# A change to a kernel

A Trainium2 kernel in raw Bass. Each change is traced through the code before it is run; then its result is given, and at the end why.

## The inputs

From the reference program:

~~~python
kernel_name = 'mk_decoder_postln_d1_seqx_r2_d1cd95'
~~~

The reference program's inputs, by name, type and shape:

~~~text
x: float32 [4, 1024, 512]
ctx_1024: float32 [4, 1024, 512]
L0_attn_wq: float32 [512, 1024]
L0_attn_wk: float32 [512, 1024]
L0_attn_wv: float32 [512, 1024]
L0_attn_wo: float32 [1024, 512]
L0_attn_rel_emb: float32 [32, 16]
L0_xattn_Wq: float32 [512, 512]
L0_xattn_bq: float32 [512]
L0_xattn_Wk: float32 [512, 512]
L0_xattn_bk: float32 [512]
L0_xattn_Wv: float32 [512, 512]
L0_xattn_bv: float32 [512]
L0_xattn_Er: float32 [1024, 32]
L0_ffn_Wg: float32 [512, 16]
L0_ffn_bg: float32 [16]
L0_ffn_w1: float32 [16, 512, 512]
L0_ffn_b1: float32 [16, 1]
L0_ffn_w2: float32 [16, 512, 512]
L0_ffn_b2: float32 [16, 1]
L0_ffn_w3: float32 [16, 512, 512]
L0_ffn_b3: float32 [16, 1]
~~~

## The kernel

This version passes the check below. Parts that the changes do not touch are left out, as marked.

~~~python
from contextlib import ExitStack
import numpy as np
import concourse.bass as bass
from concourse import mybir
F32 = mybir.dt.float32
F32R = mybir.dt.float32r
U32 = mybir.dt.uint32
ALU = mybir.AluOpType
ACT = mybir.ActivationFunctionType
AX = mybir.AxisListType
P = 128
S, D = 1024, 512
DC = D // P
ST = S // P
HALF = 512
HEADS = 16
DKV = 64
PAIRS = HEADS // 2
INNER = HEADS * DKV
IC = INNER // P
BUCKETS = 32
LINE = 2 * S
TOEP = 2 * S - P
DH = 32
QUADS = HEADS * DH // P
HPQ = P // DH
TP = 2 * ST
QG = 2 * P
GROUPS = TP // 4
XT = HPQ * ST
XV = QUADS * ST
CHUNKS = [(t, n) for t in range(ST) for n in range(0, P * (t + 1), HALF)]
NCH = len(CHUNKS)
UNITS = [(qd, t, hs) for qd in range(QUADS) for t in range(ST)
         for hs in ([(0, 1, 2, 3)] if t < ST // 2 else [(0, 1), (2, 3)])]
NU = len(UNITS)
FIRST = [sum(len(u[2]) for u in UNITS[:i]) for i in range(NU + 1)]
TURNS = [-(-len(hs) * (t + 1) // 4) for _, t, hs in UNITS]
TURN0 = [sum(TURNS[:i]) for i in range(NU + 1)]
LAST = [max(i for i, u in enumerate(UNITS) if u[:2] == (v // ST, v % ST)) for v in range(XV)]
XSCALE = float(DH) ** -0.5
E, TOPK = 16, 128
EPS = 1e-5
BIG = 3.0e38
EXTRA = 2
WXN = 3 * DC * P + EXTRA
def decoder_layer(nc, x, xT, cT, wqkv, wo, rel, onehot, wx, bv, erT, wg, bg, w1, b1, w2, b2, w3, b3,
                  row_base, ident_in, out):
    B = x.shape[0]
    ROWS = B * E
    with ExitStack() as ctx:
        def dram(name, shape):
            return nc.dram_tensor(name, shape, F32, kind="Internal").ap()
        lines_d = dram("lines_d", [HEADS, LINE])
        rows_d = dram("rows_d", [HEADS, P, LINE])
        skew_d = dram("skew_d", [XV, HPQ * P * S])
        x2_d = dram("x2_d", [B * S, D])
        y_d = dram("y_d", [B * S, D])
        logit_d = dram("logit_d", [B, E, S])
        def sem(name):
            return ctx.enter_context(nc.semaphore(name))
        psum = ctx.enter_context(nc.psum_tensor("psum", [P, 8, HALF], F32))
        SLOT = [psum[:, 0:2, :].rearrange("p a n -> p (a n)"), psum[:, 2:4, :].rearrange("p a n -> p (a n)")]
        PT = [psum[:, 4, :], psum[:, 5, :]]
        OB = [psum[:, 6, :], psum[:, 7, :]]
        TURN = [psum[:, 4, :], psum[:, 5, :], psum[:, 6, :]]
        OSUM = psum[:, 7, 0:2 * P]
        const_loaded = sem("const_loaded")
        line_made = sem("line_made")
        line_copied = sem("line_copied")
        line_stored = sem("line_stored")
        xt_loaded = sem("xt_loaded")
        xr_loaded = sem("xr_loaded")
        wo_loaded = sem("wo_loaded")
        ct_loaded = sem("ct_loaded")
        w_loaded = sem("w_loaded")
        wx_loaded = [sem(f"wx_loaded{i}") for i in range(QUADS)]
        table_loaded = [sem("table_a_loaded"), sem("table_b_loaded")]
        xt_free = sem("xt_free")
        w_free = sem("w_free")
        wx_free = sem("wx_free")
        wo_free = sem("wo_free")
        ct_free = sem("ct_free")
        table_free = [sem("table_a_free"), sem("table_b_free")]
        q_projected = sem("q_projected")
        k_projected = sem("k_projected")
        v_for_act = sem("v_for_act")
        v_for_dve = sem("v_for_dve")
        xq_projected = sem("xq_projected")
        xkv_projected = sem("xkv_projected")
# ... lines 91 to 132 left out
        def sbp(name, shape, dt=F32):
            return ctx.enter_context(nc.sbuf_tensor(name, shape, dt))
        ident = sbp("ident", [P, P])
        wg_sb = sbp("wg_sb", [P, DC, E])
        bg_sb = sbp("bg_sb", [E, 1])
        bias1 = sbp("bias1", [P, E])
        bias2 = sbp("bias2", [P, E])
        bias3 = sbp("bias3", [P, E])
        base_sb = sbp("base_sb", [B * E, 1])
        stats = sbp("stats", [P, ST, 6])
        mv = sbp("mv", [P, ST, 2])
# ... lines 144 to 148 left out
        def sb(name, shape, dt=F32):
            return attn.enter_context(nc.sbuf_tensor(name, shape, dt))
        xt = sb("xt", [P, DC, S])
        xr = sb("xr", [P, ST, D])
        wct = sb("wct", [P, DC * S])
        wo_sb = wct[:, :].rearrange("p (c n) -> p c n", c=IC)
        ct = wct[:, :].rearrange("p (c n) -> p c n", c=DC)
        w_all = sb("w_all", [P, WXN])
        w_sb = w_all[:, 0:3 * DC * P].rearrange("p (a c n) -> p a c n", a=3, c=DC)
        table = [sb("table_a", [P, TOEP]), sb("table_b", [P, TOEP])]
        wx_sb = [w_all[:, :], table[0][:, 0:WXN], table[1][:, 0:WXN], w_all[:, :]]
        wxw = [w[:, 0:3 * DC * P].rearrange("p (a c n) -> p a c n", a=3, c=DC) for w in wx_sb]
        xq = sb("xq", [P, QUADS, S])
# ... lines 162 to 182 left out
        er_sb = sb("er_sb", [P, S])
        bv_sb = sb("bv_sb", [P, D])
        lg = sc[1][0:E, :]
        HEAD = (slice(0, DKV), slice(DKV, P))
        rel_sb = sc[0][0:BUCKETS, 0:HEADS]
        onehot_sb = big[0:BUCKETS, 0:2, :].rearrange("p a n -> p (a n)").rearrange("p (c n) -> p c n", c=4)
        line_sb = big[0:HEADS, 2:4, :].rearrange("p a n -> p (a n)").rearrange("p (c n) -> p c n", c=4)
        block = attn.enter_context(nc.Block())
        def width(t):
            return P * (t + 1)
        def span(u, i):
            w = S if len(UNITS[u][2]) == 2 else HALF
            return slice(w * i, w * i + width(UNITS[u][1]))
        def probs_t(j):
            h, t = j % 2, j // 2
            return pts[:, 2 * (t // 2 % 2) + h, :, P * (t % 2):P * (t % 2) + P]
        SCORES = psum[:, 0:4, :].rearrange("p a n -> p (a n)")
        OT, OTURNED = psum[:, 7, 0:P], psum[:, 7, P:2 * P]
        CONSTS = [(ident[:, :], ident_in), (wg_sb[:, :, :], wg.rearrange("(c p) e -> p c e", p=P)),
                  (bg_sb[:, :], bg.rearrange("(e a) -> e a", a=1)),
                  (bias1[:, :], b1.rearrange("e a -> a e").to_broadcast([P, E])),
                  (bias2[:, :], b2.rearrange("e a -> a e").to_broadcast([P, E])),
                  (bias3[:, :], b3.rearrange("e a -> a e").to_broadcast([P, E])),
                  (base_sb[:, :], row_base), (bv_sb[:, :], bv.rearrange("(a d) -> a d", a=1).to_broadcast([P, D])),
                  (rel_sb, rel), (onehot_sb, onehot.rearrange("b (c n) -> b c n", c=4))] + \
                 [(er_sb[DH * i:DH * i + DH, :], erT) for i in range(HPQ)]
        NCONST = 16 * len(CONSTS)
        @block.sync
        def _(sp):
            with nc.allow_non_contiguous_dma(reason="small constants"):
                for dst, src in CONSTS:
                    sp.dma_start(dst, src).then_inc(const_loaded, 16)
            sp.wait_ge(line_copied, 1)
            sp.dma_start(lines_d, line_sb.rearrange("h c n -> h (c n)")).then_inc(line_stored, 16)
            for free in (xt_free, w_free, *table_free):
                sp.sem_inc(free, 1)
            sp.sem_inc(wo_free, 1)
            with sp.Fori(0, B) as b:
                sp.wait_ge(xt_free, 1)
                sp.sem_inc(xt_free, -1)
                sp.dma_start(xt[:, :, :], xT[bass.ds(b, 1), :, :].rearrange("a p n -> (a p) n")
                             .rearrange("p (c n) -> p c n", c=DC)).then_inc(xt_loaded, 16)
                sp.dma_start(xr[:, :, :], x[bass.ds(b, 1), :, :].rearrange("a (t p) d -> p (a t) d", p=P)
                             ).then_inc(xr_loaded, 16)
                sp.wait_ge(wo_free, 1)
                sp.sem_inc(wo_free, -1)
                sp.dma_start(wo_sb, wo.rearrange("(c p) n -> p c n", p=P)).then_inc(wo_loaded, 16)
                with sp.Fori(0, PAIRS) as hp:
                    sp.wait_ge(w_free, 1)
                    sp.sem_inc(w_free, -1)
                    sp.dma_start(w_all[:, 0:3 * DC * P],
                                 wqkv[bass.ds(hp, 1), :, :].rearrange("a p n -> (a p) n")
                                 ).then_inc(w_loaded, 16)
                    sp.wait_ge(line_stored, 16 * (HEADS + 1))
                    for i in range(2):
                        sp.wait_ge(table_free[i], 1)
                        sp.sem_inc(table_free[i], -1)
                        base = rows_d[bass.ds(2 * hp + i, 1), :, :].rearrange("a p n -> a (p n)")
                        skewed = base[:, P - 1:P - 1 + P * (LINE - 1)].rearrange("a (p n) -> (a p) n", n=LINE - 1)
                        sp.dma_start(table[i][:, :], skewed[:, 0:TOEP]).then_inc(table_loaded[i], 16)
                def load_wx(qd, free):
                    sp.wait_ge(free, 1)
                    sp.sem_inc(free, -1)
                    sp.dma_start(wx_sb[qd], wx[qd]).then_inc(wx_loaded[qd], 16)
                load_wx(0, w_free)
                load_wx(1, table_free[0])
                load_wx(2, table_free[1])
                sp.wait_ge(ct_free, 1)
                sp.sem_inc(ct_free, -1)
                sp.dma_start(ct, cT[bass.ds(b, 1), :, :].rearrange("a p n -> (a p) n")
                             .rearrange("p (c n) -> p c n", c=DC)).then_inc(ct_loaded, 16)
                def load_skewed(u):
                    qd, t, heads = UNITS[u]
                    v, w, nh = qd * ST + t, width(t), len(heads)
                    if u >= 4:
                        sp.wait_ge(max_ready, FIRST[u - 3])
                    sp.wait_ge(rel_stored[v % 3], 16 * (v // 3 + 1))
                    at = skew_d[v, P * w * heads[0] + P - 1:P * w * heads[0] + P]
                    src = bass.AP(tensor=at.tensor, offset=at.offset, ap=[[w - 1, P], [P * w, nh], [1, w]])
                    sp.dma_start(skw[u % 4].rearrange("p (h n) -> p h n", h=nh)[:, :, 0:w], src
                                 ).then_inc(skew_loaded[u % 4], 16)
                for v in range(XV):
# ... lines 265 to 274 left out
                            load_skewed(u)
                for u in range(4, NU):
                    load_skewed(u)
                sp.wait_ge(x2_ready, 1)
                sp.sem_inc(x2_ready, -1)
                for i in range(3):
                    sp.sem_inc(rel_stored[i], -16 * len(range(i, XV, 3)))
                for dst in (x2_d, y_d):
                    sp.dma_start(dst[bass.ds(b * S, S), :].rearrange("(t p) d -> p t d", p=P), xr[:, :, :]
                                 ).then_inc(x2_stored, 16)
                sp.wait_ge(logits_out, 1)
                sp.sem_inc(logits_out, -1)
                sp.dma_start(logit_d[bass.ds(b, 1), :, :].rearrange("a e n -> (a e) n"), lg
                             ).then_inc(x2_stored, 16)
                sp.wait_ge(x2_stored, 48)
                sp.sem_inc(x2_stored, -48)
        @block.gpsimd
        def _(pool):
            with pool.Fori(0, B) as b:
                with pool.Fori(0, PAIRS):
                    for k in range(TP):
                        pool.wait_ge(sums_inverted, k + 1)
                        pool.tensor_scalar(sc[k % 4][:, :], sc[k % 4][:, :], pinv[:, k % 4:k % 4 + 1], 1.0,
                                           ALU.mult, ALU.mult).then_inc(probs_scaled, 1)
                    pool.sem_inc(sums_inverted, -TP)
                def mask_future(u):
                    _, t, heads = UNITS[u]
                    pool.wait_ge(skew_loaded[u % 4], 16 * (u // 4 + 1))
                    near = skw[u % 4].rearrange("p (h n) -> p h n", h=len(heads))[:, :, P * t:P * t + P]
                    pool.affine_select(out=near, in_=near, compare_op=ALU.is_ge, fill=-BIG, base=0,
                                       pattern=[[0, len(heads)], [-1, P]], channel_multiplier=1
                                       ).then_inc(masked, 1)
                def add_output(v):
                    pool.wait_ge(ot_scaled, v + 1)
                    cols = xr[:, v % ST, P * (v // ST):P * (v // ST) + P]
                    pool.tensor_tensor(cols, o_part[:, v % 4, :], cols, ALU.add).then_inc(x_added, 1)
                for u in range(NU + 6):
                    if u < NU:
                        mask_future(u)
                    for v in range(XV):
                        if LAST[v] + 5 == u:
                            add_output(v)
                for i in range(4):
                    pool.sem_inc(skew_loaded[i], -16 * (NU // 4))
        @block.scalar
        def _(act):
            def exp_tile(k, tile, least, total, release=None):
                act.wait_ge(max_ready, k + 1)
                if release is not None:
                    act.sem_inc(release, 1)
                act.activation(tile, tile, ACT.Exp, bias=least, scale=-1.0, accum_out=total
                               ).then_inc(probs_ready, 1)
            def root_of_variance():
                act.wait_ge(var_ready, 1)
                act.sem_inc(var_ready, -1)
                act.activation(root[:, :], veps[:, :], ACT.Sqrt).then_inc(root_ready, 1)
            def even_transposes():
                for t in range(0, ST, 2):
                    act.wait_ge(pt_for_act, t // 2 + 1)
                    act.copy(xt[:, :, P * t:P * t + P], PT[0].rearrange("p (c n) -> p c n", c=DC)
                             ).then_inc(pt_by_act, 1)
                act.sem_inc(pt_for_act, -(ST // 2))
            act.wait_ge(line_made, 1)
            act.copy(line_sb, psum[0:HEADS, 0:4, :]).then_inc(line_copied, 1)
            act.wait_ge(line_stored, 16)
            for h in range(HEADS):
                act.dma_start(rows_d[h], lines_d[h:h + 1, :].to_broadcast([P, LINE])).then_inc(line_stored, 16)
            act.wait_ge(const_loaded, NCONST)
            with act.Fori(0, B):
                def copy_q():
                    act.wait_ge(q_projected, 1)
                    act.sem_inc(q_projected, -1)
                    act.copy(qf[:, :], SLOT[0]).then_inc(q_ready, 1)
                def copy_turned(t, h):
                    j = 2 * t + h
                    act.wait_ge(pt_for_act, j + 1)
                    act.copy(probs_t(j)[:, 0:4, :], TURN[2 * j % 3].rearrange("p (c n) -> p c n", c=4)).then_inc(pt_by_act, 1)
                def store_o(hp, g):
                    act.wait_ge(o_ready, g + 1)
                    act.copy(big[:, bass.ds(hp, 1), QG * g:QG * g + QG].rearrange("p a n -> p (a n)"),
                             OSUM).then_inc(o_free, 1)
                def exponentials(t):
                    for h in range(2):
                        k = 2 * t + h
                        exp_tile(k, sc[k % 4][:, :], nmax[:, k % 4:k % 4 + 1], psums[:, k % 4:k % 4 + 1],
                                 release=slot_read)
                        if t == ST - 1:
                            act.sem_inc(table_free[h], 1)
                def soften(hp, more):
                    exponentials(0)
                    act.wait_ge(v_for_act, 1)
                    act.sem_inc(v_for_act, -1)
                    act.copy(vt[:, 0:4, :], PT[0].rearrange("p (t d) -> p t d", t=4)).then_inc(v_by_act, 1)
                    exponentials(1)
                    copy_turned(0, 0)
                    copy_turned(0, 1)
                    for t in range(2, ST):
# ... lines 372 to 374 left out
                        if t >= 4 and t % 2 == 0:
                            store_o(hp, (t - 4) // 2)
                    store_o(hp, GROUPS - 2)
                    if more:
                        copy_q()
                    copy_turned(ST - 1, 0)
                    copy_turned(ST - 1, 1)
                    store_o(hp, GROUPS - 1)
                    act.sem_inc(max_ready, -TP)
                    act.sem_inc(pt_for_act, -TP)
                    act.sem_inc(o_ready, -GROUPS)
                copy_q()
                with act.Fori(0, PAIRS - 1) as pair:
                    soften(pair, True)
                soften(PAIRS - 1, False)
                root_of_variance()
                even_transposes()
                def copy_xq(qd):
                    act.wait_ge(xq_projected, qd + 1)
                    act.activation(xq[:, qd, :], SLOT[(3 * qd - 2) % 2 if qd else 0], ACT.Identity,
                                   bias=wx_sb[qd][:, WXN - 2:WXN - 1]).then_inc(xq_ready, 1)
                def copy_rel(qd, j):
                    t, n = CHUNKS[j]
                    v, m = qd * ST + t, min(HALF, width(t) - n)
                    act.wait_ge(rel_for_act, NCH * qd + j + 1)
                    if v >= 3:
                        act.wait_ge(rel_stored[v % 3], 16 * (v // 3))
                    act.copy(relb[v % 3][:, 0:2, n:n + m], psum[:, 4:6, 0:m]).then_inc(rel_by_act, 1)
                copy_xq(0)
                for qd in range(QUADS):
# ... lines 405 to 410 left out
                def copy_xturned(u, g):
                    _, t, heads = UNITS[u]
                    m, v = TURN0[u] + g, UNITS[u][0] * ST + t
                    n = P * min(4, len(heads) * (t + 1) - 4 * g)
                    at = P * (heads[0] * (t + 1) + 4 * g)
                    act.wait_ge(pt_for_act, m // 2 + 1)
                    act.copy(ptx[v % 2][:, at:at + n], TURN[m % 3][:, 0:n]).then_inc(pt_by_act, 1)
                def copy_ot(v):
                    act.wait_ge(ot_ready, v + 1)
                    act.copy(ot_sb[:, v % 2, :], OT).then_inc(ot_copied, 1)
                def xexp(u, i):
                    k = FIRST[u] + i
                    exp_tile(k, scx[u % 2][:, span(u, i)], xmax[:, k:k + 1], xsum[:, k:k + 1])
                for i in range(2):
                    act.wait_ge(rel_stored[i], 16 * len(range(i, XV, 3)))
                for u in range(NU + 4):
                    for v in range(XV):
                        if LAST[v] + 3 == u:
                            copy_ot(v)
                    for part in range(2):
# ... lines 431 to 435 left out
                        if u < NU:
                            nh = len(UNITS[u][2]) // 2
                            for i in range(nh * part, nh * part + nh):
                                xexp(u, i)
# ... lines 440 to 445 left out
        def _(dve):
            def done(ins):
                ins.then_inc(dve_self, 1)
                dve.wait_ge(dve_self, 1)
                dve.sem_inc(dve_self, -1)
            def normalize_rows():
                for t in range(ST):
                    ins = dve.bn_aggr(mv[:, t, :], stats[:, t, :])
                done(ins)
                dve.tensor_scalar(veps[:, :], mv[:, :, 1], EPS, None, ALU.add).then_inc(var_ready, 1)
                dve.wait_ge(root_ready, 1)
                dve.sem_inc(root_ready, -1)
                done(dve.reciprocal(inv[:, :], root[:, :]))
                done(dve.tensor_tensor(inv[:, :], inv[:, :], veps[:, :], ALU.mult))
                done(dve.tensor_tensor(root[:, :], root[:, :], inv[:, :], ALU.add))
                done(dve.tensor_scalar(root[:, :], root[:, :], 0.5, None, ALU.mult))
                done(dve.reciprocal(rstd[:, :], root[:, :]))
                for t in range(ST):
                    dve.tensor_scalar(xr[:, t, :], xr[:, t, :], mv[:, t, 0:1], rstd[:, t:t + 1],
                                      ALU.subtract, ALU.mult).then_inc(norm_ready, 1)
            def odd_transposes():
                for t in range(1, ST, 2):
                    dve.wait_ge(pt_for_dve, t // 2 + 1)
                    dve.tensor_copy(xt[:, :, P * t:P * t + P], PT[1].rearrange("p (c n) -> p c n", c=DC)
                                    ).then_inc(pt_by_dve, 1)
                dve.sem_inc(pt_for_dve, -(ST // 2))
            dve.wait_ge(const_loaded, NCONST)
            with dve.Fori(0, B):
                def copy_k():
                    dve.wait_ge(k_projected, 1)
                    dve.sem_inc(k_projected, -1)
                    dve.tensor_copy(kf[:, :], SLOT[1]).then_inc(k_ready, 1)
                def add_bias(t, h):
                    k = 2 * t + h
                    if t == 0:
                        dve.wait_ge(table_loaded[h], 16)
                        dve.sem_inc(table_loaded[h], -16)
                    dve.wait_ge(scores_ready, k + 1)
                    off = P * (ST - 1 - t)
                    dve.tensor_tensor_reduce(sc[k % 4][:, :], SLOT[h], table[h][:, off:off + S], -1.0,
                                             BIG, ALU.add, ALU.min, nmax[:, k % 4:k % 4 + 1]
                                             ).then_inc(max_ready, 1)
                def invert_sum(t, h):
                    k = 2 * t + h
                    dve.wait_ge(probs_ready, k + 1)
                    dve.reciprocal(pinv[:, k % 4:k % 4 + 1], psums[:, k % 4:k % 4 + 1]
                                   ).then_inc(sums_inverted, 1)
                def copy_turned(t, h):
                    j = 2 * t + h
                    dve.wait_ge(pt_for_dve, j + 1)
                    dve.tensor_copy(probs_t(j)[:, 4:8, :], TURN[(2 * j + 1) % 3].rearrange("p (c n) -> p c n", c=4)
                                    ).then_inc(pt_by_dve, 1)
# ... lines 498 to 525 left out
                copy_k()
                with dve.Fori(0, PAIRS - 1):
                    add_biases(True)
                add_biases(False)
                dve.wait_ge(xr_loaded, 16)
                dve.sem_inc(xr_loaded, -16)
                for t in range(ST):
                    dve.wait_ge(y_ready, t + 1)
                    done(dve.tensor_tensor(xr[:, t, :], SLOT[t % 2][:, 0:D], xr[:, t, :], ALU.add))
                    dve.sem_inc(y_added, 1)
                    ins = dve.bn_stats(stats[:, t, :], xr[:, t, :])
                done(ins)
                dve.sem_inc(y_ready, -ST)
                normalize_rows()
                odd_transposes()
                def copy_xk(qd, i):
                    r = 3 * qd + (2 if qd + 1 < QUADS else 1)
                    dve.wait_ge(xkv_projected, i)
                    dve.tensor_scalar(xk[:, qd, :], SLOT[r % 2], wx_sb[qd][:, WXN - 1:WXN], None, ALU.add
                                      ).then_inc(xkv_ready, 1)
                def copy_xv(qd, i):
                    r = 3 * qd + (3 if qd + 1 < QUADS else 2)
                    dve.wait_ge(xkv_projected, i)
                    bias = bv_sb[:, P * qd:P * qd + P].rearrange("p (a n) -> p a n", a=1).to_broadcast([P, ST, P])
                    dve.tensor_tensor(xv[:, qd, :, :], SLOT[r % 2].rearrange("p (t n) -> p t n", t=ST), bias, ALU.add
                                      ).then_inc(xkv_ready, 1)
                def copy_rel(qd, j):
                    t, n = CHUNKS[j]
                    v, m = qd * ST + t, min(HALF, width(t) - n)
                    dve.wait_ge(rel_for_dve, NCH * qd + j + 1)
                    if v >= 3:
                        dve.wait_ge(rel_stored[v % 3], 16 * (v // 3))
                    dve.tensor_copy(relb[v % 3][:, 2:4, n:n + m], psum[:, 6:8, 0:m]).then_inc(rel_by_dve, 1)
                for qd in range(QUADS):
                    k_at = 7 if qd + 1 < QUADS else 3
# ... lines 561 to 568 left out
                def add_relative(u, i):
                    k = FIRST[u] + i
                    at = span(u, i)
                    dve.wait_ge(scores_ready, k + 1)
                    dve.wait_ge(masked, u + 1)
                    dve.tensor_tensor_reduce(scx[u % 2][:, at], SCORES[:, at], skw[u % 4][:, at], -XSCALE, BIG,
                                             ALU.add, ALU.min, xmax[:, k:k + 1]).then_inc(max_ready, 1)
                def copy_xturned(u, g):
                    _, t, heads = UNITS[u]
                    m, v = TURN0[u] + g, UNITS[u][0] * ST + t
                    n = P * min(4, len(heads) * (t + 1) - 4 * g)
                    at = P * (heads[0] * (t + 1) + 4 * g)
                    dve.wait_ge(pt_for_dve, m // 2 + 1)
                    dve.tensor_copy(ptx[v % 2][:, at:at + n], TURN[m % 3][:, 0:n]).then_inc(pt_by_dve, 1)
                def invert_xsums(v):
                    dve.wait_ge(probs_ready, FIRST[LAST[v] + 1])
                    dve.reciprocal(xinv[:, HPQ * v:HPQ * v + HPQ], xsum[:, HPQ * v:HPQ * v + HPQ]
                                   ).then_inc(xsums_inverted, 1)
                def scale_output(v):
                    dve.wait_ge(ot_turned, v + 1)
                    dve.wait_ge(xsums_inverted, v + 1)
                    if v >= 4:
                        dve.wait_ge(x_added, v - 3)
                    scale = xinv[:, HPQ * v:HPQ * v + HPQ].rearrange("p (h a) -> p h a", a=1).to_broadcast([P, HPQ, DH])
                    dve.tensor_tensor(o_part[:, v % 4, :].rearrange("p (h d) -> p h d", h=HPQ),
                                      OTURNED.rearrange("p (h d) -> p h d", h=HPQ), scale, ALU.mult
                                      ).then_inc(ot_scaled, 1)
                for i in (2, 0, 1):
                    dve.wait_ge(rel_stored[i], 16 * len(range(i, XV, 3)))
                for u in range(NU + 4):
                    for part in range(2):
                        if u < NU:
                            nh = len(UNITS[u][2]) // 2
                            for i in range(nh * part, nh * part + nh):
                                add_relative(u, i)
# ... lines 604 to 621 left out
                for t in range(ST):
                    ins = dve.bn_stats(stats[:, t, :], xr[:, t, :])
                done(ins)
                normalize_rows()
# ... lines 626 to 633 left out
                done(ins)
                dve.sem_inc(logits_copied, 1)
                dve.sem_inc(logits_out, 1)
        @block.tensor
        def _(pe):
            def transpose_rows():
                for t in range(ST):
                    pe.wait_ge(norm_ready, t + 1)
                    if t >= 2:
                        pe.wait_ge(pt_by_dve if t % 2 else pt_by_act, t // 2)
                    for c in range(DC):
                        mm = pe.transpose(PT[t % 2][:, P * c:P * c + P], xr[:, t, P * c:P * c + P], ident[:, :])
                    mm.then_inc(pt_for_dve if t % 2 else pt_for_act, 1)
                pe.wait_ge(pt_by_act, ST // 2)
                pe.wait_ge(pt_by_dve, ST // 2)
                pe.sem_inc(pt_by_act, -(ST // 2))
                pe.sem_inc(pt_by_dve, -(ST // 2))
                pe.sem_inc(norm_ready, -ST)
            pe.wait_ge(const_loaded, NCONST)
            for c in range(4):
                mm = pe.matmul(psum[0:HEADS, c, :], rel_sb, onehot_sb[:, c, :], start=True, stop=True)
            mm.then_inc(line_made, 1)
            pe.sem_inc(o_free, 2)
            with pe.Fori(0, B):
                pe.wait_ge(xt_loaded, 16)
                pe.sem_inc(xt_loaded, -16)
                def project_qk(a):
                    if a == 0:
                        pe.wait_ge(w_loaded, 16)
                        pe.sem_inc(w_loaded, -16)
                    for n in range(2):
                        for c in range(DC):
                            mm = pe.matmul(psum[:, 2 * a + n, :], w_sb[:, a, c, :],
                                           xt[:, c, HALF * n:HALF * n + HALF], start=(c == 0), stop=(c == DC - 1))
                    mm.then_inc((q_projected, k_projected)[a], 1)
                def project_v(n):
                    for t in range(4):
                        tok = P * (4 * n + t)
                        for c in range(DC):
                            mm = pe.matmul(PT[n][:, P * t:P * t + P], xt[:, c, tok:tok + P],
                                           w_sb[:, 2, c, :], start=(c == 0), stop=(c == DC - 1))
                    mm.then_inc((v_for_act, v_for_dve)[n], 1)
                def score(t):
# ... lines 677 to 683 left out
                    for n in range(2):
                        for h in range(2):
                            mm = pe.matmul(psum[:, 2 * h + n, :], qf[HEAD[h], P * t:P * t + P],
                                           kf[HEAD[h], HALF * n:HALF * n + HALF], start=True, stop=True)
                            if n == 1:
                                mm.then_inc(scores_ready, 1)
                def turn(t, h):
                    j = 2 * t + h
                    pe.wait_ge(probs_scaled, j + 1)
                    for half in range(2):
# ... lines 694 to 702 left out
                        for c in range(4):
                            col = P * (4 * half + c)
                            mm = pe.transpose(TURN[(2 * j + half) % 3][:, P * c:P * c + P], sc[j % 4][:, col:col + P], ident[:, :])
                        mm.then_inc((pt_for_act, pt_for_dve)[half], 1)
                def weigh(g, half):
                    pe.wait_ge((pt_by_act, pt_by_dve)[half], 4 * g + 4)
                    if half == 0:
                        pe.wait_ge(o_free, g + 2)
                    for c in range(4 * half, 4 * half + 4):
                        for h in range(2):
                            mm = pe.matmul(OSUM[HEAD[h], :], vt[:, c, HEAD[h]],
                                           pts[:, 2 * (g % 2) + h, c, :], start=(c == 0), stop=(c == ST - 1))
                    if half == 1:
                        mm.then_inc(o_ready, 1)
# ... lines 717 to 745 left out
                project_qk(1)
                with pe.Fori(0, PAIRS - 1):
                    attend(True)
                attend(False)
                pe.wait_ge(o_free, 2)
                pe.wait_ge(wo_loaded, 16)
                pe.sem_inc(wo_loaded, -16)
                for t in range(ST):
                    if t >= 2:
                        pe.wait_ge(y_added, t - 1)
                    for c in range(IC):
                        mm = pe.matmul(SLOT[t % 2][:, 0:D], big[:, c, P * t:P * t + P], wo_sb[:, c, :],
                                       start=(c == 0), stop=(c == IC - 1))
                    mm.then_inc(y_ready, 1)
                pe.wait_ge(y_added, ST)
                pe.sem_inc(y_added, -ST)
                pe.sem_inc(ct_free, 1)
                transpose_rows()
                pe.wait_ge(ct_loaded, 16)
                pe.sem_inc(ct_loaded, -16)
                def project_part(r, a, qd, part):
                    if part == 0:
                        if r >= 2:
                            pe.wait_ge(*evacuated(r - 2))
                        if a == 0:
                            pe.wait_ge(wx_loaded[qd], 16)
                            pe.sem_inc(wx_loaded[qd], -16)
                        if r == 5:
                            pe.sem_inc(wx_free, 1)
                    if a < 2:
                        n = part // 2
                        for c in range(2 * (part % 2), 2 * (part % 2) + 2):
                            mm = pe.matmul(psum[:, 2 * (r % 2) + n, :], wxw[qd][:, a, c, :],
                                           (xt, ct)[a][:, c, HALF * n:HALF * n + HALF], start=(c == 0),
                                           stop=(c == DC - 1))
                    else:
                        for t in range(2 * part, 2 * part + 2):
                            for c in range(DC):
                                mm = pe.matmul(SLOT[r % 2][:, P * t:P * t + P], ct[:, c, P * t:P * t + P],
                                               wxw[qd][:, 2, c, :], start=(c == 0), stop=(c == DC - 1))
                    if part == 3:
                        mm.then_inc((xq_projected, xkv_projected, xkv_projected)[a], 1)
                def evacuated(r):
                    if r == 0:
                        return xq_ready, 1
                    i, step = (r - 1) // 3, (r - 1) % 3
                    if i == QUADS - 1:
                        return xkv_ready, 2 * i + step + 1
                    return (xq_ready, i + 2) if step == 0 else (xkv_ready, 2 * i + step)
                def relative(qd, j):
# ... lines 796 to 802 left out
                    for h in range(HPQ):
                        mm = pe.matmul(psum[:, 4 + h, 0:m], xq[DH * h:DH * h + DH, qd, P * t:P * t + P],
                                       er_sb[DH * h:DH * h + DH, S - w + n:S - w + n + m], start=True, stop=True)
                        if h == 1:
                            mm.then_inc(rel_for_act, 1)
# ... lines 808 to 823 left out
                def xscore(u):
# ... lines 825 to 828 left out
                    for n in range(0, w, HALF):
                        m = min(HALF, w - n)
                        for i, h in enumerate(heads):
                            at = span(u, i).start + n
                            mm = pe.matmul(SCORES[:, at:at + m], xq[DH * h:DH * h + DH, qd, P * t:P * t + P],
                                           xk[DH * h:DH * h + DH, qd, n:n + m], start=True, stop=True)
                            if n + m == w:
                                mm.then_inc(scores_ready, 1)
                def xturn(u, g):
                    _, t, heads = UNITS[u]
                    m = TURN0[u] + g
                    if m >= 3:
                        pe.wait_ge((pt_by_dve, pt_by_act)[m % 2], (m - 3) // 2 + 1)
                    for i in range(4 * g, min(4 * g + 4, len(heads) * (t + 1))):
                        if i % (t + 1) == 0 or i == 4 * g:
                            pe.wait_ge(probs_ready, FIRST[u] + i // (t + 1) + 1)
                        at = span(u, i // (t + 1)).start + P * (i % (t + 1))
                        mm = pe.transpose(TURN[m % 3][:, P * (i % 4):P * (i % 4) + P], scx[u % 2][:, at:at + P],
                                          ident[:, :])
                    mm.then_inc((pt_for_act, pt_for_dve)[m % 2], 1)
                def xweigh(v):
                    qd, t = v // ST, v % ST
                    if v >= 1:
                        pe.wait_ge(ot_scaled, v)
                    pe.wait_ge(pt_by_act, (TURN0[LAST[v] + 1] + 1) // 2)
                    pe.wait_ge(pt_by_dve, TURN0[LAST[v] + 1] // 2)
                    for c in range(t + 1):
                        for h in range(HPQ):
                            at = P * (h * (t + 1) + c)
                            mm = pe.matmul(OT[DH * h:DH * h + DH, :], xv[:, qd, c, DH * h:DH * h + DH],
                                           ptx[v % 2][:, at:at + P], start=(c == 0), stop=(c == t))
                    mm.then_inc(ot_ready, 1)
                def turn_back(v):
                    pe.wait_ge(ot_copied, v + 1)
                    pe.transpose(OTURNED, ot_sb[:, v % 2, :], ident[:, :]).then_inc(ot_turned, 1)
                for u in range(NU + 4):
                    if u < NU:
# ... lines 866 to 879 left out
                transpose_rows()
                for free in (w_free, *table_free, wo_free):
                    pe.sem_inc(free, 1)
                pe.sem_inc(probs_ready, -FIRST[NU])
# ... lines 884 to 887 left out
                for n in range(2):
                    for c in range(DC):
                        mm = pe.matmul(OB[n][0:E, :], wg_sb[:, c, :], xt[:, c, HALF * n:HALF * n + HALF],
                                       start=(c == 0), stop=(c == DC - 1))
                mm.then_inc(logits_ready, 1)
# ... lines 893 to 897 left out
        def sf(name, shape, dt=F32):
            return ffn.enter_context(nc.sbuf_tensor(name, shape, dt))
# ... lines 900 to 922 left out
        BANK = [psum[:, i, :] for i in range(8)]
# ... lines 924 to 946 left out
        def store_rows(sp, b):
            sp.wait_ge(fin_ready, b + 1)
            sp.dma_start(out[b].rearrange("(t p) d -> p t d", p=P), fin[b % 2][:, :, :]
                         ).then_inc(fin_stored[b % 2], 16)
        @block2.sync
        def _(sp):
            sp.dma_start(pr[:, :], logit_d.rearrange("b e n -> (b e) n")).then_inc(lg_loaded, 16)
            for n in range(2):
                sp.sem_inc(we_free[n], 1)
            with sp.Fori(0, E) as e:
                for n, w in enumerate((w1, w2, w3)):
                    sp.wait_ge(we_free[n], 1)
                    sp.sem_inc(we_free[n], -1)
                    sp.dma_start(w_e[n][:, :, :], w[bass.ds(e, 1), :, :].rearrange("a (c p) n -> p (a c) n", p=P)
                                 ).then_inc(we_loaded[n], 16)
            sp.wait_ge(experts_done, 1)
            for b in range(B):
                if b >= 2:
                    sp.wait_ge(fin_stored[b % 2], 16 * (b // 2))
                sp.dma_start(fin[b % 2][:, :, :], y_d[b * S:b * S + S, :].rearrange("(t p) d -> p t d", p=P)
                             ).then_inc(fin_loaded[b % 2], 16)
                if b >= 1:
                    store_rows(sp, b - 1)
            store_rows(sp, B - 1)
            for i in range(min(2, B)):
                sp.wait_ge(fin_stored[i], 16 * ((B + 1 - i) // 2))
        @block2.gpsimd
        def _(pool):
            def gather(e):
                pool.tensor_copy(idx_g[:, :], rows[:, :, bass.ds(e, 1)].rearrange("p b a -> p (b a)")
                                 ).then_inc(idx_copied, 1)
                pool.wait_ge(idx_copied, 1)
                pool.sem_inc(idx_copied, -1)
                for b in range(B):
                    pool.indirect_dma_start(tok[:, b, :], None, x2_d,
                                            bass.IndirectOffsetOnAxis(ap=idx_g[:, b:b + 1], axis=0)
                                            ).then_inc(gathered[b], 16)
            pool.wait_ge(picks_done, 1)
            gather(0)
            pool.sem_inc(oute_free, 1)
            with pool.Fori(0, E) as e:
                pool.wait_ge(tok_free, 1)
                pool.sem_inc(tok_free, -1)
                pool.tensor_copy(idx_s[:, :], idx_g[:, :]).then_inc(idx_copied, 1)
                pool.wait_ge(idx_copied, 1)
                pool.sem_inc(idx_copied, -1)
                gather(e + 1)
                pool.wait_ge(oute_ready, 1)
                pool.sem_inc(oute_ready, -1)
                for b in range(B):
                    pool.indirect_dma_start(y_d, bass.IndirectOffsetOnAxis(ap=idx_s[:, b:b + 1], axis=0),
                                            oute[:, b, :], None, compute_op=ALU.add).then_inc(scattered[b], 16)
                for b in range(B):
                    pool.wait_ge(scattered[b], 16 * (e + 1))
                pool.sem_inc(oute_free, 1)
            for b in range(B):
                pool.wait_ge(gathered[b], 16 * (E + 1))
            pool.sem_inc(experts_done, 1)
        @block2.scalar
        def _(act):
            act.wait_ge(row_max_ready, 1)
            act.activation(pr[:, :], pr[:, :], ACT.Exp, bias=rmax[:, :], accum_out=rsum[:, :]
                           ).then_inc(row_exp_ready, 1)
            for b in range(B):
                act.wait_ge(fin_var, b + 1)
                act.activation(froot[:, b % 2, :], fve[:, b % 2, :], ACT.Sqrt).then_inc(fin_root, 1)
        @block2.vector
        def _(dve):
            def done(ins):
                ins.then_inc(dve_self, 1)
                dve.wait_ge(dve_self, 1)
                dve.sem_inc(dve_self, -1)
# ... lines 1019 to 1032 left out
            dve.memset(rows[:, :, E:E + 1], 0)
            dve.tensor_scalar(row_no[:, :], top_at[:, :], base_sb[:, 0:1], None, ALU.add).then_inc(picked, 1)
            dve.wait_ge(picks_turned, 1)
            dve.tensor_copy(rows[:, :, 0:E], BANK[0][:, 0:ROWS].rearrange("p (b e) -> p b e", b=B))
# ... lines 1037 to 1039 left out
            NT = B * P
            with dve.Fori(0, E) as e:
                for c in range(DC):
                    dve.wait_ge(bank_full, c + 1)
                    dve.tensor_copy(tokT[:, c, :], BANK[c][:, 0:NT]).then_inc(bank_empty, 1)
                for layer in range(2):
                    for c in range(DC):
                        dve.wait_ge(bank_full, DC * (layer + 1) + c + 1)
                        src = BANK[4 * (1 - layer) + c][:, 0:NT]
                        dve.tensor_scalar(hid[layer][:, c, :], src, (bias1, bias2)[layer][:, bass.ds(e, 1)], 0.0,
                                          ALU.add, ALU.max).then_inc(bank_empty, 1)
                dve.wait_ge(oute_free, 1)
                dve.sem_inc(oute_free, -1)
                for b in range(B):
                    dve.wait_ge(bank_full, 3 * DC + b + 1)
                    dve.tensor_scalar(oute[:, b, :], BANK[4 + b], bias3[:, bass.ds(e, 1)],
                                      vals[:, b, bass.ds(e, 1)], ALU.add, ALU.mult).then_inc(bank_empty, 1)
                dve.sem_inc(bank_full, -(3 * DC + B))
                done(dve.drain())
# ... lines 1059 to 1082 left out
        def _(pe):
            pe.wait_ge(picked, 1)
            pe.transpose(BANK[0][:, 0:ROWS], row_no[:, :], ident[0:ROWS, 0:ROWS])
            pe.transpose(BANK[1][:, 0:ROWS], top[:, :], ident[0:ROWS, 0:ROWS]).then_inc(picks_turned, 1)
            NT = B * P
            with pe.Fori(0, E) as e:
                for b in range(B):
                    pe.wait_ge(gathered[b], 16 * (e + 1))
                for c in range(DC):
                    pe.wait_ge(bank_empty, c + 1)
                    for b in range(B):
                        mm = pe.transpose(BANK[c][:, P * b:P * b + P], tok[:, b, P * c:P * c + P], ident[:, :])
                    mm.then_inc(bank_full, 1)
                for layer in range(2):
                    src = (tokT, hid[0])[layer]
                    for o in range(DC):
                        pe.wait_ge(bank_empty, DC * (layer + 1) + o + 1)
                        if o == 0:
                            pe.wait_ge(bank_empty, 8 + DC * (layer + 1))
                            pe.wait_ge(we_loaded[layer], 16)
                            pe.sem_inc(we_loaded[layer], -16)
                            pe.sem_inc((tok_free, we_free[0])[layer], 1)
                        for c in range(DC):
                            mm = pe.matmul(BANK[4 * (1 - layer) + o][:, 0:NT], w_e[layer][:, c, P * o:P * o + P],
                                           src[:, c, :], start=(c == 0), stop=(c == DC - 1))
                        mm.then_inc(bank_full, 1)
                    if layer == 0:
                        pe.sem_inc(we_free[2], 1)
                pe.wait_ge(bank_empty, 8 + 3 * DC)
                pe.sem_inc(we_free[1], 1)
                pe.wait_ge(we_loaded[2], 16)
                pe.sem_inc(we_loaded[2], -16)
                for b in range(B):
                    for c in range(DC):
                        mm = pe.matmul(BANK[4 + b], hid[1][:, c, P * b:P * b + P], w_e[2][:, c, :],
                                       start=(c == 0), stop=(c == DC - 1))
                    mm.then_inc(bank_full, 1)
                pe.sem_inc(bank_empty, -(3 * DC + B))
        ffn.close()
_BUCKETS, _FAR = 32, 128
def _bucket_of_distance():
    rel = np.arange(-(S - 1), S + 1)
    n, half = np.abs(rel), _BUCKETS // 2
    exact = half // 2
    far = exact + (np.log(np.maximum(n, 1).astype(np.float32) / np.float32(exact))
                   / np.float32(np.log(_FAR / exact)) * np.float32(half - exact)).astype(np.int32)
    bucket = (rel > 0) * half + np.where(n < exact, n, np.minimum(far, half - 1))
    return (np.arange(_BUCKETS)[:, None] == bucket[None, :]).astype(np.float32)
def kernel(**inputs):
# ... lines 1132 to 1135 left out
    def columns(t):
        return t.reshape(nb, S, DC, P).transpose(0, 3, 2, 1).reshape(nb, P, DC * S)
    def chunks(w, groups):
        return w.reshape(DC, P, groups, P).transpose(2, 1, 0, 3)
    wqkv = np.stack([chunks(a[f"attn_w{n}"], PAIRS) for n in "qkv"], 2).reshape(PAIRS, P, 3 * DC * P)
# ... lines 1141 to 1145 left out
        rel=a["attn_rel_emb"], onehot=_bucket_of_distance(), wx=wx, bv=a["xattn_bv"], erT=a["xattn_Er"].T,
        wg=a["ffn_Wg"], bg=a["ffn_bg"], w1=a["ffn_w1"], b1=a["ffn_b1"], w2=a["ffn_w2"], b2=a["ffn_b2"],
        w3=a["ffn_w3"], b3=a["ffn_b3"],
        row_base=np.repeat(np.arange(nb) * S, E).astype(np.float32)[:, None], ident_in=np.eye(P, dtype=np.float32))
    nc = bacc.Bacc("TRN2", target_bir_lowering=False, num_devices=1)
    feeds, aps = {}, {}
    for name, v in arrays.items():
        v = np.ascontiguousarray(v)
        feeds[f"{name}_dram"] = v
        aps[name] = nc.dram_tensor(f"{name}_dram", v.shape, mybir.dt.from_np(v.dtype), kind="ExternalInput").ap()
    out = nc.dram_tensor("out_dram", (nb, S, D), F32, kind="ExternalOutput").ap()
# ... lines 1157 to 1160 left out
~~~

## The check

Each version is built for the chip and then run in the instruction-level simulator with its race detector on. The run must end, and the outputs must be finite and agree with the reference within bounds. A version can fail by a data race, a semaphore race, a deadlock, NaN or inf, wrong values, a read of memory that it has not written, or a refusal by the build. The simulator fills memory that was never written with NaN and refuses most reads of bytes that still belong to an earlier tile.

## Change 1, to the kernel above

~~~diff
--- before.py
+++ after.py
@@ -69,6 +69,8 @@
         line_made = sem("line_made")
         line_copied = sem("line_copied")
         line_stored = sem("line_stored")
+        first_loaded = sem("first_loaded")
+        rows_stored = [sem("rows_stored_first"), sem("rows_stored_rest")]
         xt_loaded = sem("xt_loaded")
         xr_loaded = sem("xr_loaded")
         wo_loaded = sem("wo_loaded")
@@ -198,22 +200,19 @@
             return pts[:, 2 * (t // 2 % 2) + h, :, P * (t % 2):P * (t % 2) + P]
         SCORES = psum[:, 0:4, :].rearrange("p a n -> p (a n)")
         OT, OTURNED = psum[:, 7, 0:P], psum[:, 7, P:2 * P]
-        CONSTS = [(ident[:, :], ident_in), (wg_sb[:, :, :], wg.rearrange("(c p) e -> p c e", p=P)),
+        FIRST_CONSTS = [(rel_sb, rel), (onehot_sb, onehot.rearrange("b (c n) -> b c n", c=4)), (ident[:, :], ident_in)]
+        CONSTS = [(wg_sb[:, :, :], wg.rearrange("(c p) e -> p c e", p=P)),
                   (bg_sb[:, :], bg.rearrange("(e a) -> e a", a=1)),
                   (bias1[:, :], b1.rearrange("e a -> a e").to_broadcast([P, E])),
                   (bias2[:, :], b2.rearrange("e a -> a e").to_broadcast([P, E])),
                   (bias3[:, :], b3.rearrange("e a -> a e").to_broadcast([P, E])),
-                  (base_sb[:, :], row_base), (bv_sb[:, :], bv.rearrange("(a d) -> a d", a=1).to_broadcast([P, D])),
-                  (rel_sb, rel), (onehot_sb, onehot.rearrange("b (c n) -> b c n", c=4))] + \
+                  (base_sb[:, :], row_base), (bv_sb[:, :], bv.rearrange("(a d) -> a d", a=1).to_broadcast([P, D]))] + \
                  [(er_sb[DH * i:DH * i + DH, :], erT) for i in range(HPQ)]
         NCONST = 16 * len(CONSTS)
         @block.sync
         def _(sp):
-            with nc.allow_non_contiguous_dma(reason="small constants"):
-                for dst, src in CONSTS:
-                    sp.dma_start(dst, src).then_inc(const_loaded, 16)
-            sp.wait_ge(line_copied, 1)
-            sp.dma_start(lines_d, line_sb.rearrange("h c n -> h (c n)")).then_inc(line_stored, 16)
+            for dst, src in FIRST_CONSTS:
+                sp.dma_start(dst, src).then_inc(first_loaded, 16)
             for free in (xt_free, w_free, *table_free):
                 sp.sem_inc(free, 1)
             sp.sem_inc(wo_free, 1)
@@ -222,24 +221,26 @@
                 sp.sem_inc(xt_free, -1)
                 sp.dma_start(xt[:, :, :], xT[bass.ds(b, 1), :, :].rearrange("a p n -> (a p) n")
                              .rearrange("p (c n) -> p c n", c=DC)).then_inc(xt_loaded, 16)
-                sp.dma_start(xr[:, :, :], x[bass.ds(b, 1), :, :].rearrange("a (t p) d -> p (a t) d", p=P)
-                             ).then_inc(xr_loaded, 16)
-                sp.wait_ge(wo_free, 1)
-                sp.sem_inc(wo_free, -1)
-                sp.dma_start(wo_sb, wo.rearrange("(c p) n -> p c n", p=P)).then_inc(wo_loaded, 16)
-                with sp.Fori(0, PAIRS) as hp:
+                for hp in range(PAIRS):
                     sp.wait_ge(w_free, 1)
                     sp.sem_inc(w_free, -1)
-                    sp.dma_start(w_all[:, 0:3 * DC * P],
-                                 wqkv[bass.ds(hp, 1), :, :].rearrange("a p n -> (a p) n")
-                                 ).then_inc(w_loaded, 16)
-                    sp.wait_ge(line_stored, 16 * (HEADS + 1))
+                    sp.dma_start(w_all[:, 0:3 * DC * P], wqkv[hp]).then_inc(w_loaded, 16)
+                    if hp == 0:
+                        sp.wait_ge(rows_stored[0], 16 * 2)
+                    if hp == 1:
+                        sp.wait_ge(rows_stored[1], 16 * (HEADS - 2))
                     for i in range(2):
                         sp.wait_ge(table_free[i], 1)
                         sp.sem_inc(table_free[i], -1)
-                        base = rows_d[bass.ds(2 * hp + i, 1), :, :].rearrange("a p n -> a (p n)")
-                        skewed = base[:, P - 1:P - 1 + P * (LINE - 1)].rearrange("a (p n) -> (a p) n", n=LINE - 1)
+                        base = rows_d[2 * hp + i].rearrange("p n -> (p n)")
+                        skewed = base[P - 1:P - 1 + P * (LINE - 1)].rearrange("(p n) -> p n", n=LINE - 1)
                         sp.dma_start(table[i][:, :], skewed[:, 0:TOEP]).then_inc(table_loaded[i], 16)
+                    if hp == 0:
+                        sp.dma_start(xr[:, :, :], x[bass.ds(b, 1), :, :].rearrange("a (t p) d -> p (a t) d", p=P)
+                                     ).then_inc(xr_loaded, 16)
+                        sp.wait_ge(wo_free, 1)
+                        sp.sem_inc(wo_free, -1)
+                        sp.dma_start(wo_sb, wo.rearrange("(c p) n -> p c n", p=P)).then_inc(wo_loaded, 16)
                 def load_wx(qd, free):
                     sp.wait_ge(free, 1)
                     sp.sem_inc(free, -1)
@@ -290,6 +291,9 @@
                 sp.sem_inc(x2_stored, -48)
         @block.gpsimd
         def _(pool):
+            with nc.allow_non_contiguous_dma(reason="small constants"):
+                for dst, src in CONSTS:
+                    pool.dma_start(dst, src).then_inc(const_loaded, 16)
             with pool.Fori(0, B) as b:
                 with pool.Fori(0, PAIRS):
                     for k in range(TP):
@@ -336,10 +340,12 @@
                 act.sem_inc(pt_for_act, -(ST // 2))
             act.wait_ge(line_made, 1)
             act.copy(line_sb, psum[0:HEADS, 0:4, :]).then_inc(line_copied, 1)
+            act.wait_ge(line_copied, 1)
+            act.dma_start(lines_d, line_sb.rearrange("h c n -> h (c n)")).then_inc(line_stored, 16)
             act.wait_ge(line_stored, 16)
             for h in range(HEADS):
-                act.dma_start(rows_d[h], lines_d[h:h + 1, :].to_broadcast([P, LINE])).then_inc(line_stored, 16)
-            act.wait_ge(const_loaded, NCONST)
+                act.dma_start(rows_d[h], lines_d[h:h + 1, :].to_broadcast([P, LINE])
+                              ).then_inc(rows_stored[h >= 2], 16)
             with act.Fori(0, B):
                 def copy_q():
                     act.wait_ge(q_projected, 1)
@@ -469,7 +475,6 @@
                     dve.tensor_copy(xt[:, :, P * t:P * t + P], PT[1].rearrange("p (c n) -> p c n", c=DC)
                                     ).then_inc(pt_by_dve, 1)
                 dve.sem_inc(pt_for_dve, -(ST // 2))
-            dve.wait_ge(const_loaded, NCONST)
             with dve.Fori(0, B):
                 def copy_k():
                     dve.wait_ge(k_projected, 1)
@@ -649,7 +654,7 @@
                 pe.sem_inc(pt_by_act, -(ST // 2))
                 pe.sem_inc(pt_by_dve, -(ST // 2))
                 pe.sem_inc(norm_ready, -ST)
-            pe.wait_ge(const_loaded, NCONST)
+            pe.wait_ge(first_loaded, 16 * len(FIRST_CONSTS))
             for c in range(4):
                 mm = pe.matmul(psum[0:HEADS, c, :], rel_sb, onehot_sb[:, c, :], start=True, stop=True)
             mm.then_inc(line_made, 1)
@@ -761,6 +766,7 @@
                 pe.sem_inc(y_added, -ST)
                 pe.sem_inc(ct_free, 1)
                 transpose_rows()
+                pe.wait_ge(const_loaded, NCONST)
                 pe.wait_ge(ct_loaded, 16)
                 pe.sem_inc(ct_loaded, -16)
                 def project_part(r, a, qd, part):
~~~

### Trace

1. Hunks, in the diff's order.
- Three new semaphores: `first_loaded` and the pair `rows_stored`.
- `CONSTS` is split. `FIRST_CONSTS` holds `rel_sb` (in `sc[0]`), `onehot_sb` (in `big`) and `ident`. The other 7 + 4 = 11 entries stay in `CONSTS`.
- Sync: only the three first constants are sent, on `first_loaded`. `sp.wait_ge(line_copied, 1)` and the `lines_d` store are gone.
- Sync, in the batch loop: `PAIRS` becomes a Python loop. `rows_stored` waits replace the `line_stored` wait, and the `xr` and `wo_sb` loads move behind the first tables.
- Gpsimd: issues `CONSTS` on `const_loaded`.
- Scalar: waits on its own `line_copied`, issues the `lines_d` store, sends row DMAs to `rows_stored[h >= 2]`, and loses its `const_loaded` wait.
- Vector: loses its `const_loaded` wait.
- Tensor: opens on `first_loaded >= 48`, and waits on `const_loaded` after the first `transpose_rows()`.

2. First constants. Three DMAs of 16 give 48, and `16 * len(FIRST_CONSTS)` is 48. The wait is for the full total, so no partial completion meets it. The matmul operands are `rel_sb` and `onehot_sb`, both in this list, and `ident` is here too, so the transposes in `transpose_rows` have it. None of the three sources has an element-strided last dim in the printed views, so leaving the `allow_non_contiguous_dma` scope is not a visible problem.

3. Late constants: does anything read them before they land? `er_sb` is read in `relative`, which PE reaches after `pe.wait_ge(const_loaded, NCONST)`, 176. `bv_sb` is read by Vector in `copy_xv` behind `xkv_projected`, which PE raises after that wait. `wg_sb` is read by PE later still. The expert biases and `base_sb` are used in the second block. The line reading `bg_sb` is left out; its data come with `logits_ready`, also after the wait. The semaphore is never reduced, so the wait holds in every batch trip. These reads are ordered.

4. The line store. Scalar writes `line_sb` with `act.copy(...).then_inc(line_copied, 1)`, waits for `line_copied`, then starts the DMA. The added wait matters, since issuing from the same engine is not completion of the copy. `act.wait_ge(line_stored, 16)` then covers both the read of `big` and the write of `lines_d`; the sixteen row DMAs follow. Scalar's first `store_o` write into `big` comes after that in its own stream. `onehot_sb` also lies in `big`, but PE finished reading it before `line_made`. This part is ordered.

5. Row semaphores. Heads 0 and 1 add 32 to `rows_stored[0]`; heads 2 to 15 add 14 * 16 = 224 to `rows_stored[1]`. Sync waits for 32 at `hp == 0`, and for `16 * (HEADS - 2)` = 224 at `hp == 1`. Pair 0 reads rows 0 and 1, pair 1 rows 2 and 3, pair 7 rows 14 and 15. Each wait takes the whole of its semaphore, so every DMA it covers has landed. The flat view of `rows_d[2 * hp + i]` gives the same offsets as before: from 127, rows of 2047, first 1920 taken.

6. The moved loads: can sync stall? At trip 0 `w_free`, both `table_free` and `wo_free` have been raised once by sync. The order is w, two tables, `xr`, `wo`, then pair 1. PE's attention needs no `xr`; Vector waits for `xr_loaded` only after all pairs. In the next batch PE raises the same four after its second `transpose_rows()`. The old `xr` has been read out by then, because sync waited for `x2_stored >= 48`. No cycle appears.

7. The removed block and what went with it: `sp.wait_ge(line_copied, 1)` stood in front of the batch loop on sync. What did it order besides the store of `lines_d`? PE's opening matmuls write `psum[0:HEADS, c, :]` for c = 0..3, banks 0 to 3. Scalar reads the same banks in `act.copy(line_sb, psum[0:HEADS, 0:4, :])`. PE's next writer is `project_qk`, with `psum[:, 2 * a + n, :]`: banks 0 and 1 for a = 0, and 2 and 3 for a = 1, all 128 partitions, including 0 to 15.

8. In the old code PE came to `project_qk` behind `pe.wait_ge(xt_loaded, 16)`. The `xt` DMA was issued by sync only after `line_copied`, so the wait on `xt_loaded` implied that Scalar's read had finished. In the new code sync issues three small DMAs, raises `xt_free` and `w_free` itself, and starts the `xt` and `w_all` loads at once. Neither depends on Scalar. PE's chain is now `first_loaded`, line matmuls, `o_free`, `xt_loaded`, `w_loaded`, projection.

9. Does another line restore the order? The first `rows_stored` wait on sync comes after both the `xt` and the `w_all` loads are issued, so it does not gate them. `pe.wait_ge(const_loaded, NCONST)` is far later and comes from Gpsimd. `line_copied` is now waited on only by Scalar in the printed code. `q_projected` goes from PE to Scalar, so it orders Scalar's later copy and not PE's write. Part of PE's code between `weigh` and `project_qk(1)`, and parts of `score`, are left out; no printed line shows a wait on `line_copied` by PE, and the diff adds none.

10. Is the overlap real in time? The copy begins only when PE's four line matmuls end, and covers 2048 elements per partition, which by ScalarE's rate of about 0.83 ns each is some 1.9 microseconds. PE is free as soon as its last line matmul is done, so only the 2 MiB `xt` load and the 768 KiB weight load hold it back. These were started alongside the first constants. Whichever comes first in one run, nothing orders the pair. The Trainium skill's PSUM page says that a TensorE write and a ScalarE read on one bank and quadrant at once are a collision, and that the hardware does not arbitrate.

11. Remaining places. Scalar's and Vector's lost `const_loaded` waits cost nothing, by step 3. `sc[0]` holds `rel_sb` until Vector's first `add_bias`, which waits for `scores_ready`, raised by PE after it read `rel_sb`. Gpsimd's new DMAs write buffers separate from the attention's working tiles, as far as the printed allocations show.

12. Weighing: the semaphore totals, the late constants and the moved loads all hold up. One ordering is lost: Scalar's read of PSUM banks 0 to 3 against PE's first Q/K projection into them, formerly carried through sync. That is a write after read with no printed edge between them, and the race detector should report it early in the run. Only an unseen wait in PE's left-out lines would alter this. The forecast is a data race on PSUM.

Verdict before the run: it fails with a data race (chance of passing: 13 in 100).

### Result

The version failed with a data race.

~~~text
PsumBankConflict: PSUM bank conflict (core 0): PE WRITE(psum) and the earlier Activation READ(psum) both use PSUM bank 0, partitions 0-31, and nothing orders them: the earlier instruction is Activation instruction #1 and engine PE is only synchronized with Activation instructions through #0.
Prior Instruction I-748 : ACT TensorCopy wait:S[line_made]>=1 out=[dt.float32@big_set+2048:[[8192, 16], [1, 2048]]] in=[dt.float32@psum_set:[[4096, 16], [1, 2048]]]  update:S[line_copied]++1
Current Instruction I-2965 :  PE Matmult out=[dt.float32@psum_set:[[4096, 128], [1, 512]]] in=[dt.float32@xt_set:[[4096, 128], [1, 512]], dt.float32@w_all_set:[[1538, 128], [1, 128]]] start_tensor_calc=True stop_tensor_calc=False tile_size=(128, 128) tile_position=(0, 0) 
~~~

## Trying a fix

Steps 7 to 9 found this fault: PE's I-2965 is the first Q/K matmul into bank 0, and ACT's I-748 is the `line_sb` copy that raises `line_copied`. PE needs its own wait on `line_copied` before the batch loop, leaving sync's early loads intact.

~~~diff
--- before.py
+++ after.py
@@ -659,4 +659,5 @@
                 mm = pe.matmul(psum[0:HEADS, c, :], rel_sb, onehot_sb[:, c, :], start=True, stop=True)
             mm.then_inc(line_made, 1)
+            pe.wait_ge(line_copied, 1)
             pe.sem_inc(o_free, 2)
             with pe.Fori(0, B):
~~~

The wait puts Scalar's read of banks 0 to 3 before every later PE write. The copy needs only `line_made`, raised before the wait, so no cycle forms. `line_copied` reaches 1 and no printed line lowers it, so Scalar's wait also holds. The remaining risk is a second ordering that sync's old wait or the removed `const_loaded` waits carried for left-out lines. The printed lines show none, so a pass is likely. Chance of passing: 89 in 100.

The patched version passed the check.

The run confirms that PE's new wait on `line_copied` removes the conflict and hides no second fault that the check finds; the patched version was not run on a chip. The patch cures the fault and adds no more order than needed. It gives up only the overlap of the copy with PE's first projection. Directly before the `Fori`, after `pe.sem_inc(o_free, 2)`, the same wait would serve.

## Why change 1 failed

The deciding rule is the one on the Trainium skill's PSUM page: two engines in one bank and quadrant at once collide, and nothing arbitrates. Before the change, sync's `line_copied` wait ahead of the `xt` load protected these banks through `xt_loaded`. A chip would be harmed if the accesses overlap in time; whether the loads end that soon was not run.

The trace in hindsight. The forecast was right, by the true cause. Steps 7 and 8 decided it. Step 9 left open an unseen PE wait; the message settles that none orders this pair, and the passing run of the patched version agrees. Recounted: 48 for the first constants, 11 entries and 176 for the rest, 32 and 224 for the rows, 1920 taken from rows of 2047.

Step 10's "some 1.9 microseconds" is a slip: 2048 × 0.833 ns is 1706 ns, and with the ScalarE page's fixed 186 ns it is about 1.9, so the total stands only with that term, which the step does not name. Step 3 rested partly on left-out lines for `bg_sb`.

To carry over. When a wait is removed from a queue or moved to another, list every later instruction that the old wait also held back, directly or through the semaphores those instructions raise, and check what still orders each conflicting access. Here that is PE's next write to PSUM banks 0 to 3 after Scalar's read.
